# A change to a kernel

A Trainium2 kernel in raw Bass. Each change is traced through the code before it is run; then its result is given, and at the end why.

## The inputs

From the reference program:

~~~python
kernel_name = 'mk_adaln_d2_jaxref_r8_97fc39'
~~~

The reference program's inputs, by name, type and shape:

~~~text
L0_attn_x: float32 [4, 1024, 128]
L0_attn_norm1_g: float32 [128]
L0_attn_norm1_b: float32 [128]
L0_attn_qkv_w: float32 [384, 128]
L0_attn_proj_w: float32 [128, 128]
L0_attn_proj_b: float32 [128]
L0_attn_norm2_g: float32 [128]
L0_attn_norm2_b: float32 [128]
L0_attn_fc1_w: float32 [512, 128]
L0_attn_fc1_b: float32 [512]
L0_attn_fc2_w: float32 [128, 512]
L0_attn_fc2_b: float32 [128]
L0_ffn_shared_up: float32 [2, 64, 128]
L0_ffn_shared_down: float32 [2, 128, 64]
L0_ffn_routed_up: float32 [16, 64, 128]
L0_ffn_routed_down: float32 [16, 128, 64]
L0_ffn_router_w: float32 [16, 128]
L0_c: float32 [4, 128]
L0_wmod: float32 [128, 768]
L1_attn_ln_gamma: float32 [128]
L1_attn_ln_beta: float32 [128]
L1_attn_Wq: float32 [128, 1024]
L1_attn_Wk: float32 [128, 1024]
L1_attn_Wv: float32 [128, 1024]
L1_attn_Wo: float32 [1024, 128]
L1_ffn_gate_W: float32 [8, 128]
L1_ffn_w1_e: float32 [8, 128, 512]
L1_ffn_w3_e: float32 [8, 128, 512]
L1_ffn_w2_e: float32 [8, 512, 128]
L1_ffn_w1_s: float32 [8, 128, 64]
L1_ffn_w3_s: float32 [8, 128, 64]
L1_ffn_w2_s: float32 [8, 64, 128]
L1_c: float32 [4, 128]
L1_wmod: float32 [128, 768]
~~~

## The kernel

This version passes the check below. Parts that the changes do not touch are left out, as marked.

~~~python
from contextlib import ExitStack
import numpy as np
import concourse.bass as bass
from concourse import mybir
F32 = mybir.dt.float32
F32R = mybir.dt.float32r
BF16 = mybir.dt.bfloat16
ACT = mybir.ActivationFunctionType
ALU = mybir.AluOpType
AX = mybir.AxisListType
B, N, D = 4, 1024, 128
T = N // 128
HALF = 512
NHALF = N // HALF
TPH = T // NHALF
EPS_LN = 1e-5
EPS_ATTN = 1e-6
H0, DH0 = 16, 8
HID = 512
FC = HID // 128
E0, K0, SH0 = 16, 4, 2
CH0 = (E0 + SH0) // 2
H1, DH1 = 16, 64
PAIRS = H1 // 2
E1, K1N, F1 = 8, 2, 512
EX1 = E1 + 1
FCH = F1 // 128
UNITS = FCH * NHALF
WBUF = 2
NEXT = 1
RING = 4
NINV = 4
MODS = 6
GW = 16
NAUX = 32
MROW = 96
KEXACT = MROW + 2
ST_AT, EXP_AT, PV_AT, COPIED_AT, NORM_AT, UNIT_AT = 1, 1, RING, 1, 3, 2
ADD_AT, SUM_AT = 4, 2
MAX_TILES = [([], []), ([], []), ([], [0]), ([1], [2]), ([3], [4]), ([5], [6]), ([7], []), ([], [])]
C_IDENT, C_DIST, C_MASK, C_SLOPE = 0, 128, 256, 384
C_SELB = C_SLOPE + 2 * H1
C_SELD = C_SELB + (CH0 - 1) * 128
C_AUXQ = C_SELD + (EX1 + 1) * 128
C_END = C_AUXQ + N
def split12(x):
    x = x.astype(np.float32)
    c = (x * np.float32(4097)).astype(np.float32)
    hi = (c - (c - x)).astype(np.float32)
    return hi, (x - hi).astype(np.float32)
def cut8(x):
    return (x.astype(np.float32).view(np.uint32) & np.uint32(0xFFFF0000)).view(np.float32)
# ... lines 53 to 84 left out
LN_TAGS = ["a2", "b0", "c0", "c1", "d0"]
TR_TAGS = ["a1", "a2", "b0", "c1", "d0"]
BATCH_SEMS = (
# ... lines 88 to 103 left out
def network(nc, a):
    auxrows = nc.dram_tensor("auxrows", [H1, NAUX, N], F32).ap()
    ctx = ExitStack()
    with ctx:
        def sb(name, shape, dt=F32):
            return ctx.enter_context(nc.sbuf_tensor(name, shape, dt))
        S = {n: ctx.enter_context(nc.semaphore(n)) for n in BATCH_SEMS}
        first, last = S[BATCH_SEMS[0]].num, S[BATCH_SEMS[-1]].num
        assert last - first == len(BATCH_SEMS) - 1
        G = {n: ctx.enter_context(nc.semaphore(n)) for n in
# ... lines 114 to 142 left out
        hT = sb("hT", [128, N])
        A = sb("A", [128, 8, N])
# ... lines 145 to 147 left out
        mv = sb("mv", [128, T, 2])
        veps = sb("veps", [128, T])
        rstd = sb("rstd", [128, T])
        rmax = sb("rmax", [128, 3, T])
        rlog = sb("rlog", [128, T, GW])
        rexp = sb("rexp", [128, T, GW])
        prob = sb("prob", [128, 2, T, GW + 8])
        top8 = sb("top8", [128, T, 8])
        hit = sb("hit", [128, T, GW + 8])
        gate = sb("gate", [128, 3, T, GW])
        gparts = sb("gparts", [128, T, 3 * GW], BF16)
        grows = sb("grows", [128, N], BF16)
        whead = [sb(f"whead{s}", [128, 3 * DH1]) for s in range(2)]
        Ka = [sb(f"Ka{s}", [128, N], F32R) for s in range(2)]
        Kb = [sb(f"Kb{s}", [128, N], F32R) for s in range(2)]
        Qa = [sb(f"Qa{s}", [128, N], F32R) for s in range(2)]
        Qb = [sb(f"Qb{s}", [128, N], F32R) for s in range(2)]
        V1 = [sb(f"V1{s}", [128, T, DH1]) for s in range(2)]
        ones = sb("ones", [128, DH1])
        sinv = [sb(f"sinv{s}", [128, HALF]) for s in range(2)]
        pfull = sb("pfull", [128, RING, N])
        R = sb("R", [128, 6, N], F32R)
        opair = sb("opair", [128, N])
        spair = sb("spair", [128, N])
        small = opair[:, 0:256].rearrange("p (a b) -> p a b", b=128)
        mhalf = sb("mhalf", [128, NHALF, T])
        mneg = sb("mneg", [128, T])
        mparts = sb("mparts", [128, T, 2], BF16)
        wex = [sb(f"wex{i}", [128, 3 * F1]) for i in range(WBUF)]
        P = ctx.enter_context(nc.psum_tensor("P", [128, 8, HALF], F32))
        def tok_(t):
            return t.rearrange("p (t d) -> p t d", d=D)
# ... lines 180 to 192 left out
        def banks(i, n=2, rows=slice(0, 128)):
            return P[rows, i:i + n, :].rearrange("p a b -> p (a b)")
        def tiles(i):
            return P[:, i:i + 2, :].rearrange("p a (t d) -> p (a t) d", d=D)
        def half(t, i):
            return t[:, i * HALF:(i + 1) * HALF]
        def tok(t):
            return t.rearrange("p (t d) -> p t d", d=D)
        def over(v, shape):
            return v.unsqueeze(1).to_broadcast(shape)
        def col(v, n):
            return v.unsqueeze(2).to_broadcast([128, T, n])
        vpsum = P[:, 5, :].rearrange("p (t d) -> p t d", d=DH1)
        def bank_t(i, t):
            return P[:, i + t // TPH, (t % TPH) * D:(t % TPH + 1) * D]
        def end_batch(e, b):
            e.drain().then_inc(G["batch_ended"], 1)
            v = e.snap(b + 2) if not isinstance(b, int) else b + 2
            e.wait_ge(G["batch_open"], v)
            e.sem_inc(G["passed"], 1)
        block = ctx.enter_context(nc.Block())
        NLOAD = 11
        NSET, NPOOL = 2, 7
        @block.sync
        def _(sp):
            sp.dma_start(cT[:, :, :], a["cT"]).then_inc(G["modw_in"], 16)
            sp.dma_start(modb[:, :, :].rearrange("p a b -> p (a b)"), a["wmod"]).then_inc(G["modw_in"], 16)
            def load_rows(b):
                sp.dma_start(A[:, 5, :].rearrange("p (t d) -> p t d", d=D), a["x"][b]).then_inc(S["next_in"], 16)
            def load_mods(b):
                sp.dma_start(modnext, a["modrows"].rearrange("b (m d) -> b m d", d=D)[b, 0:2].partition_broadcast(128)).then_inc(S["next_mod"], 16)
# ... lines 224 to 237 left out
            def meet(v):
                sp.wait_ge(G["batch_ended"], v)
                sp.sem_inc(G["passed"], 1)
                sp.sem_clear(range(first, last + 1))
                sp.drain().then_inc(G["batch_open"], 1)
            sp.wait_ge(G["aux_kept"], 16)
            sp.wait_ge(G["modT_copied"], 7)
            sp.wait_ge(G["set_done"], NSET)
            sp.wait_ge(G["pool_set"], NPOOL)
            sp.wait_ge(S["next_in"], 16)
            sp.wait_ge(S["next_mod"], 16)
            meet(4)
            with sp.Fori(0, B) as b:
                v = sp.snap(b * 16 + 16)
                sp.wait_ge(G["x_out"], v)
                sp.sem_inc(G["passed"], 1)
                sp.dma_start(x[:, :, :], a["x"][b]).then_inc(S["x_in"], 16)
                sp.dma_start(modb[:, :, :], a["modrows"].rearrange("b (m d) -> b m d", d=D)[b].partition_broadcast(128)).then_inc(S["mod_in"], 16)
                def load_head(g, s):
                    sp.dma_start(whead[s][:, :], a["whead"][g]).then_inc(S[f"wh_in{s}"], 16)
                def load_aux(g, s):
                    sp.dma_start(Ka[s][64:96, :].bitcast(F32), auxrows[g]).then_inc(S[f"aux_in{s}"], 16)
                load_head(0, 0)
                load_head(1, 1)
                load_aux(0, 0)
                load_aux(1, 1)
                for e in range(WBUF):
                    sp.dma_start(wex[e][:, :], a["wex"][e]).then_inc(S[f"w1_in{e}"], 16)
                with sp.Fori(0, PAIRS - 1) as p:
                    va, vb = sp.snap(2 * p + 1), sp.snap(2 * p + 2)
                    ua, ub = sp.snap(2 * T * p + T + ST_AT), sp.snap(2 * T * p + 2 * T + ST_AT)
                    sp.wait_ge(S["v_mm"], va)
                    sp.sem_inc(G["passed"], 1)
                    load_head(2 * p + 2, 0)
                    sp.wait_ge(S["st_mm"], ua)
                    sp.sem_inc(G["passed"], 1)
                    load_aux(2 * p + 2, 0)
                    sp.wait_ge(S["v_mm"], vb)
                    sp.sem_inc(G["passed"], 1)
                    load_head(2 * p + 3, 1)
                    sp.wait_ge(S["st_mm"], ub)
                    sp.sem_inc(G["passed"], 1)
                    load_aux(2 * p + 3, 1)
                sp.wait_ge(S["o1_mm"], T)
                load_rows((b + 1) % B)
                load_mods((b + 1) % B)
                with sp.Fori(0, (EX1 - 1) // WBUF - 1) as r:
                    vs = [sp.snap(3 * (r * WBUF + i + 1)) for i in range(WBUF)]
                    for i in range(WBUF):
                        sp.wait_ge(S["w_low"], vs[i])
                        sp.sem_inc(G["passed"], 1)
                        sp.dma_start(wex[i][:, :], a["wex"][(r + 1) * WBUF + i]).then_inc(S[f"w1_in{i}"], 16)
# ... lines 290 to 302 left out
        def _(pool):
# ... lines 304 to 311 left out
            def front_root(r, nth):
                pool.wait_ge(S["f_eps"], 2 * r + nth)
                pool.tensor_tensor(rstd[:, 0:2], veps[:, 0:2], halfneg[:, 0:2], ALU.pow).then_inc(S["f_rstd"], 1)
# ... lines 315 to 323 left out
            with pool.Fori(0, B) as b:
                def scale(out, w, m, sem):
                    pool.tensor_tensor(out, w, over(modb[:, m, :], list(w.shape)), ALU.mult).then_inc(S[sem], 1)
# ... lines 327 to 329 left out
                def inverse_root(tag):
                    for i in range(NHALF):
                        ts = slice(i * TPH, (i + 1) * TPH)
                        pool.wait_ge(S["ln_eps"], NHALF * LN_TAGS.index(tag) + i + 1)
                        pool.tensor_tensor(rstd[:, ts], veps[:, ts], halfneg[:, ts], ALU.pow).then_inc(S["ln_rstd"], 1)
# ... lines 335 to 338 left out
                def add_head(s, n):
                    for j in range(1, T):
                        k = T * n + j
                        pool.wait_ge(S["exp_done"], k + 1 + EXP_AT)
                        if j == 1:
                            pool.wait_ge(S["sum_mm"], n - 1 + SUM_AT)
                            pool.tensor_tensor(psum8[s][:, :], pfull[:, 0, :], pfull[:, 1, :], ALU.add).then_inc(S["p_added"], 1)
                        else:
                            pool.wait_ge(S["p_added"], (T - 1) * n + j - 1 + ADD_AT)
                            pool.tensor_tensor(psum8[s][:, :], psum8[s][:, :], pfull[:, j % RING, :], ALU.add).then_inc(S["p_added"], 1)
                pool.sem_inc(S["p_added"], ADD_AT)
                pool.sem_inc(S["sum_mm"], SUM_AT)
# ... lines 351 to 354 left out
                def low_weights(n, q, m):
                    pool.wait_ge(S["w_high"], 3 * n + m + 1)
                    cols = slice(m * F1, (m + 1) * F1)
                    pool.tensor_tensor(wl[q][:, cols], wex[q][:, cols], wh[q][:, cols].bitcast(F32), ALU.subtract).then_inc(S["w_low"], 1)
                def expert(n, q, r=None):
                    for u in range(UNITS):
                        i = u % 2
                        if r is not None and u in (2, 6):
                            front_root(r, 1 if u == 2 else 2)
                        pool.wait_ge(S["silu_done"], n * UNITS + u + 1 + UNIT_AT)
                        if u == 0:
                            pool.wait_ge(S["gates_in"], n * NHALF + NHALF)
                        pool.wait_ge(S["gu_done"], n * UNITS + u - 1 + UNIT_AT)
                        pool.tensor_tensor(half(gsilu, i), half(silu, i), half(gatesb[q], i), ALU.mult).then_inc(S["silu_gated"], 1)
                        if NEXT < u <= NEXT + 3:
                            low_weights(n + 1, 1 - q, u - NEXT - 1)
# ... lines 371 to 379 left out
        def _(dve):
            tens = [128, T, D]
            cst = A[:, 0:5, :].rearrange("p a b -> p (a b)")
            def half_moments(tag, i, src):
                nth = NHALF * LN_TAGS.index(tag) + i
                for t in range(i * TPH, (i + 1) * TPH):
                    dve.bn_stats(stats[:, t, :], src[:, t, :]).then_inc(S["ln_moments"], 1)
                dve.wait_ge(S["ln_moments"], (2 * nth + 1) * TPH)
                for t in range(i * TPH, (i + 1) * TPH):
                    dve.bn_aggr(mv[:, t, :], stats[:, t, :]).then_inc(S["ln_moments"], 1)
                dve.wait_ge(S["ln_moments"], (2 * nth + 2) * TPH)
                ts = slice(i * TPH, (i + 1) * TPH)
                dve.tensor_scalar(veps[:, ts], mv[:, ts, 1], EPS_LN, None, ALU.add).then_inc(S["ln_eps"], 1)
            def half_norm(tag, i, src, dst):
                dve.wait_ge(S["ln_rstd"], NHALF * LN_TAGS.index(tag) + i + 1)
                for t in range(i * TPH, (i + 1) * TPH):
                    dve.tensor_scalar(dst[:, t, :], src[:, t, :], mv[:, t, 0:1], rstd[:, t:t + 1],
                                      ALU.subtract, ALU.mult).then_inc(S["ln_norm"], 1)
            def residual(dst, bank, src, i, sem):
                ts = slice(i * TPH, (i + 1) * TPH)
                dve.tensor_tensor(dst[:, ts, :], P[:, bank + i, :].rearrange("p (t d) -> p t d", d=D), src[:, ts, :], ALU.add).then_inc(S[sem], 1)
                dve.wait_ge(S[sem], i + 1)
            def hT_half(tag, bank, scale, bias):
                dve.wait_ge(S["turned"], NHALF * TR_TAGS.index(tag) + 1)
                dve.tensor_scalar(half(hT, 0), P[:, bank, :], scale, bias, ALU.mult, ALU.add).then_inc(S["hT_dve"], 1)
            def router(tag, n, k, bank, bank2, table, factor):
                logits = P[:, bank, 0:T * n].rearrange("p (t e) -> p t e", e=n)
# ... lines 407 to 441 left out
            def moments(src, r, nth):
                dve.sem_inc(G["passed"], 1)
                for i in range(2):
                    dve.bn_stats(stats[:, i, :], src[:, 2 * r + i, :]).then_inc(S["f_moments"], 1)
                dve.wait_ge(S["f_moments"], 8 * r + 4 * nth - 2)
                dve.sem_inc(G["passed"], 1)
                for i in range(2):
                    dve.bn_aggr(mv[:, i, :], stats[:, i, :]).then_inc(S["f_moments"], 1)
                dve.wait_ge(S["f_moments"], 8 * r + 4 * nth)
                dve.tensor_scalar(veps[:, 0:2], mv[:, 0:2, 1], EPS_LN, None, ALU.add).then_inc(S["f_eps"], 1)
            def scaled(dst, src, r, nth, sem):
                dve.wait_ge(S["f_rstd"], 2 * r + nth)
                for i in range(2):
                    dve.tensor_scalar(dst[:, 2 * r + i, :], src[:, 2 * r + i, :], mv[:, i, 0:1], rstd[:, i:i + 1],
                                      ALU.subtract, ALU.mult).then_inc(S[sem], 1)
# ... lines 457 to 473 left out
            def first_moments(src, nth):
                for t in range(T):
                    dve.bn_stats(stats[:, t, :], src[:, t, :]).then_inc(S["f_moments"], 1)
                dve.wait_ge(S["f_moments"], (2 * nth - 1) * T)
                for t in range(T):
                    dve.bn_aggr(mv[:, t, :], stats[:, t, :]).then_inc(S["f_moments"], 1)
                dve.wait_ge(S["f_moments"], 2 * nth * T)
                dve.tensor_scalar(veps[:, :], mv[:, :, 1], EPS_LN, None, ALU.add).then_inc(S["f_eps"], 1)
            def first_norm(dst, src, nth, sem):
                dve.wait_ge(S["f_rstd"], nth)
                for t in range(T):
                    dve.tensor_scalar(dst[:, t, :], src[:, t, :], mv[:, t, 0:1], rstd[:, t:t + 1],
                                      ALU.subtract, ALU.mult).then_inc(S[sem], 1)
# ... lines 487 to 538 left out
            with dve.Fori(0, B) as b:
# ... lines 540 to 572 left out
                for i in range(NHALF):
                    dve.wait_ge(S["proj_mm"], (i + 1) * TPH)
                    residual(x1, 4, h, i, "x1_done")
                    half_moments("a2", i, x1)
# ... lines 577 to 587 left out
                for i in range(NHALF):
                    dve.wait_ge(S["fc2_mm"], (i + 1) * TPH)
                    residual(x, 4, x, i, "xa_done")
                    half_moments("b0", i, x)
# ... lines 592 to 607 left out
                for i in range(NHALF):
                    half_norm("c0", i, x, xn)
                    ts = slice(i * TPH, (i + 1) * TPH)
                    part = [128, TPH, D]
                    dve.wait_ge(S["ln_norm"], LN_TAGS.index("c0") * T + (i + 1) * TPH)
                    dve.tensor_tensor(h[:, ts, :], xn[:, ts, :], over(modb[:, MODS + 1, :], part), ALU.mult).then_inc(S["modulated"], 1)
                    dve.wait_ge(S["modulated"], 2 * i + 1)
# ... lines 615 to 620 left out
                def invert(s, n, c):
                    if c == 0:
                        dve.wait_ge(S["s_copied"], n + 1)
                    cols = slice(c * HALF // NINV, (c + 1) * HALF // NINV)
                    dve.reciprocal(sinv[s][:, cols], sinv[s][:, cols]).then_inc(S["s_inv"], 1)
                def normed(s, n, p):
                    dve.wait_ge(S["s_inv"], (n + 1) * NINV)
                    dve.wait_ge(S["o_copied"], n + 1 + COPIED_AT)
                    for i in range(NHALF):
                        rows = slice(64 * i, 64 * i + 64)
                        dve.tensor_tensor(half(A[64 * s:64 * s + 64, p, :], i), ohead[s][rows, :], sinv[s][rows, :], ALU.mult).then_inc(S["o_norm"], 1)
                def prep(s, n, done=None, pair=None):
                    dve.wait_ge(S["st_mm"], T * (n - 1) + ST_AT if not (isinstance(n, int) and n == 0) else ST_AT)
                    dve.wait_ge(S["q_hi"], n + 1)
                    dve.tensor_tensor(Qb[s][0:64, :], banks(6, 2, slice(0, 64)), Qa[s][0:64, :].bitcast(F32), ALU.subtract).then_inc(S["q_lo"], 1)
                    dve.wait_ge(S["k_hi"], n + 1)
                    dve.tensor_tensor(Kb[s][64:128, :], banks(6, 2, slice(64, 128)), Ka[s][0:64, :].bitcast(F32), ALU.subtract).then_inc(S["k_lo"], 1)
                    for t in range(T):
                        for i in range(NHALF):
                            dve.wait_ge(S["max_mm"], (n * T + t) * NHALF + i + 1)
                            dve.tensor_reduce(mhalf[:, i, t:t + 1], P[:, 6 + i, :], AX.X, ALU.max, negate=True).then_inc(S["max_red"], 1)
                    dve.wait_ge(S["max_red"], (n + 1) * T * NHALF)
                    dve.tensor_tensor(mneg[:, :], mhalf[:, 0, :], mhalf[:, 1, :], ALU.min).then_inc(S["max_both"], 1)
# ... lines 644 to 661 left out
                for i in range(NHALF):
                    dve.wait_ge(S["o1_mm"], (i + 1) * TPH)
                    residual(x, 0, x, i, "xc_done")
                    half_moments("d0", i, x)
# ... lines 666 to 670 left out
                def low_unit(c, i):
                    dve.wait_ge(S["gu_high"], c + 1)
                    dve.wait_ge(S["downd_mm"], c - 1 + UNIT_AT)
                    dve.tensor_tensor(half(gul, i), half(gu, i), half(guh, i).bitcast(F32), ALU.subtract).then_inc(S["gu_low"], 1)
                def expert(n, r=None, parts=()):
                    for u in range(UNITS):
                        c, i = n * UNITS + u, u % 2
                        for at, part in parts:
                            if at == u:
                                front(r, part)
                        if not (isinstance(c, int) and c == 0):
                            low_unit(c - 1, 1 - i)
                        dve.wait_ge(S["w3_mm"], c + 1)
                        dve.wait_ge(S["silu_gated"], c + 1 + UNIT_AT)
                        dve.wait_ge(S["gu_low"], c - 1 + UNIT_AT)
                        dve.tensor_tensor(half(gu, i), P[:, 4 + i, :], half(gsilu, i), ALU.mult).then_inc(S["gu_done"], 1)
                dve.wait_ge(S["hT_high"], 1)
                dve.tensor_tensor(hTl[:, :], hT[:, :], hTh[:, :].bitcast(F32), ALU.subtract).then_inc(S["hT_low"], 1)
                dve.sem_inc(S["gu_done"], UNIT_AT)
                dve.sem_inc(S["gu_low"], UNIT_AT)
# ... lines 691 to 701 left out
        def _(act):
# ... lines 703 to 705 left out
            def hT_half(tag, bank, scale, bias):
                act.wait_ge(S["vec_copied"], 1)
                act.wait_ge(S["turned"], NHALF * TR_TAGS.index(tag) + 2)
                act.activation(half(hT, 1), P[:, bank + 1, :], ACT.Identity, bias=bias, scale=scale).then_inc(S["hT_act"], 1)
            act.wait_ge(G["set_done"], NSET)
            act.wait_ge(G["pool_set"], NPOOL)
            end_batch(act, -1)
            with act.Fori(0, B) as b:
# ... lines 714 to 718 left out
                act.wait_ge(S["o0_turned"], 2)
                act.activation(half(A[:, 7, :], 1), P[:, 7, :], ACT.Copy).then_inc(S["o0_done_a"], 1)
                hT_half("a2", 0, vecs[:, 2:3], vecs[:, 3:4])
                for u in range(FC * NHALF):
                    c, i = u // NHALF, u % NHALF
                    act.wait_ge(S["fc1_mm"], u + 1)
                    act.activation(half(A[:, c, :], i), P[:, 2 + u % 2, :], ACT.Gelu, bias=vecs[:, 4 + c:5 + c]).then_inc(S["fc1_act"], 1)
                hT_half("b0", 6, modv[:, 4:5], modv[:, 3:4])
                act.wait_ge(S["rb_sub"], 1)
                act.activation(rexp[:, :, 0:E0], rlog[:, :, 0:E0], ACT.Exp).then_inc(S["rb_exp"], 1)
                for u in range(CH0 * NHALF):
                    act.wait_ge(S["up_mm"], u + 1)
                    if u >= 4:
                        if u - 4 < NHALF:
                            act.wait_ge(S["downb_mm"], u - 4 + 1)
                        else:
                            act.wait_ge(S["up_gated"], u - 4 - NHALF + 1)
                    act.activation(A[:, (u % 4) // 2, (u % 2) * HALF:(u % 2 + 1) * HALF], P[:, 2 + u % 3, :], ACT.Gelu).then_inc(S["up_act"], 1)
                hT_half("c1", 6, vecs[:, 4 + FC:5 + FC], vecs[:, 5 + FC:6 + FC])
                def values(s, n):
                    act.wait_ge(S["v_mm"], n + 1)
                    act.wait_ge(S["pv_done"], PV_AT if isinstance(n, int) and n == 0 else T * (n - 1) + PV_AT)
                    act.activation(V1[s][:, :, :], vpsum, ACT.Copy).then_inc(S["v_in"], 1)
                def q_high(s, n):
                    act.wait_ge(S["st_mm"], ST_AT if isinstance(n, int) and n == 0 else T * (n - 1) + ST_AT)
                    act.wait_ge(S["qk_mm"], n + 1)
                    act.activation(Qa[s][0:64, :], banks(6, 2, slice(0, 64)), ACT.Copy).then_inc(S["q_hi"], 1)
                def k_high(s, n):
                    act.activation(Ka[s][0:64, :], banks(6, 2, slice(64, 128)), ACT.Copy).then_inc(S["k_hi"], 1)
                def q_again(s, n):
                    act.wait_ge(S["q_hi"], n + 1)
                    act.activation(Qb[s][64:128, :], Qa[s][0:64, :].bitcast(F32), ACT.Copy).then_inc(S["q_dup"], 1)
                def k_again(s, n):
                    act.wait_ge(S["k_hi"], n + 1)
                    act.activation(Kb[s][0:64, :], Ka[s][0:64, :].bitcast(F32), ACT.Copy).then_inc(S["k_dup"], 1)
                def sums(s, n):
                    act.wait_ge(S["sum_mm"], n + 1 + SUM_AT)
                    act.wait_ge(S["o_norm"], 2 * n - 2 + NORM_AT)
                    act.activation(sinv[s][:, :], P[:, 5, :], ACT.Copy).then_inc(S["s_copied"], 1)
                def maxima(s, n):
                    act.wait_ge(S["m_row"], n + 1)
                    act.activation(Qa[s][MROW:MROW + 2, :], banks(6, 2, slice(0, 2)), ACT.Copy).then_inc(S["m_in"], 1)
                def exps(k, j, n):
                    act.wait_ge(S["st_mm"], k + 1 + ST_AT)
                    act.wait_ge(S["pv_done"], k + 1 - RING + PV_AT)
                    if j % T >= RING:
                        act.wait_ge(S["p_added"], (T - 1) * n + max(j % T - RING, 1) + ADD_AT)
                    else:
                        act.wait_ge(S["p_added"], (T - 1) * (n - 1) + j % T + RING + ADD_AT)
                    act.activation(pfull[:, j % RING, :], banks(2 * (j % 2)), ACT.Exp, scale=DH1 ** -0.5).then_inc(S["exp_done"], 1)
                def outputs(s, n):
                    act.wait_ge(S["pv_done"], (n + 1) * T + PV_AT)
                    act.wait_ge(S["o_norm"], 2 * n - 2 + NORM_AT)
                    act.activation(ohead[s], P[:, 4, :], ACT.Copy).then_inc(S["o_copied"], 1)
                def pair(p, is_first, is_last):
                    for j in range(2 * T):
                        k, s, jj = 2 * T * p + j, j // T, j % T
                        n = 2 * p + s
                        ahead = not (is_last and s == 1)
                        behind = not (is_first and s == 0)
                        if ahead and jj == 0:
                            q_high(1 - s, n + 1)
                        if ahead and jj == T - 1:
                            maxima(1 - s, n + 1)
                            values(1 - s, n + 1)
                        if jj < T - 1:
                            exps(k + 1, jj + 1, n)
                        elif ahead:
                            exps(k + 1, 0, n + 1)
                        if ahead and jj == 0:
                            k_high(1 - s, n + 1)
                        if behind and jj == 0:
                            outputs(1 - s, n - 1)
                        if ahead and jj == 1:
                            q_again(1 - s, n + 1)
                        if ahead and jj == 2:
                            k_again(1 - s, n + 1)
                        if behind and jj == 3:
                            sums(1 - s, n - 1)
                act.sem_inc(S["exp_done"], EXP_AT)
                act.sem_inc(S["o_copied"], COPIED_AT)
                act.wait_ge(S["hT_act"], TR_TAGS.index("c1") + 1)
                q_high(0, 0)
                k_high(0, 0)
                values(0, 0)
                q_again(0, 0)
                k_again(0, 0)
                maxima(0, 0)
                exps(0, 0, 0)
                pair(0, True, False)
                with act.Fori(1, PAIRS - 1) as p:
                    pair(p, False, False)
                pair(PAIRS - 1, False, True)
                outputs(1, H1 - 1)
                sums(1, H1 - 1)
                hT_half("d0", 6, modv[:, MODS + 4:MODS + 5], modv[:, MODS + 3:MODS + 4])
                act.wait_ge(S["rd_sub"], 1)
                act.activation(rexp[:, :, 0:E1], rlog[:, :, 0:E1], ACT.Exp).then_inc(S["rd_exp"], 1)
                act.wait_ge(S["hT_dve"], len(TR_TAGS))
                act.wait_ge(S["hT_act"], len(TR_TAGS))
                act.activation(hTh[:, :], hT[:, :], ACT.Copy).then_inc(S["hT_high"], 1)
                def high_weights(n, q, m, loads):
                    act.wait_ge(S[f"w1_in{q}"], loads)
                    cols = slice(m * F1, (m + 1) * F1)
                    act.activation(wh[q][:, cols], wex[q][:, cols], ACT.Copy).then_inc(S["w_high"], 1)
                def gates(n, q):
                    for i in range(NHALF):
                        act.wait_ge(S["bcd_mm"], n * NHALF + i + 1)
                        act.activation(half(gatesb[q], i), P[:, 6 + i, :], ACT.Copy).then_inc(S["gates_in"], 1)
                def high_unit(c, i):
                    act.wait_ge(S["gu_done"], c + 1 + UNIT_AT)
                    act.wait_ge(S["downd_mm"], c - 1 + UNIT_AT)
                    act.activation(half(guh, i), half(gu, i), ACT.Copy).then_inc(S["gu_high"], 1)
                def expert(n, q, loads):
                    for u in range(UNITS):
                        c, i = n * UNITS + u, u % 2
                        act.wait_ge(S["w1_mm"], c + 1)
                        act.wait_ge(S["silu_gated"], c - 1 + UNIT_AT)
                        act.activation(half(silu, i), P[:, 2 + i, :], ACT.Silu).then_inc(S["silu_done"], 1)
                        if NEXT <= u < NEXT + 3:
                            high_weights(n + 1, 1 - q, u - NEXT, loads)
                        if not (isinstance(c, int) and c == 0):
                            high_unit(c - 1, 1 - i)
                        if u == UNITS - 2:
                            gates(n + 1, 1 - q)
# ... lines 844 to 854 left out
        def _(pe):
# ... lines 856 to 869 left out
            def turn(tag, bank):
                for t in range(T):
                    if tag in LN_TAGS:
                        pe.wait_ge(S["ln_norm"], LN_TAGS.index(tag) * T + t + 1)
                    tr = pe.transpose(bank_t(bank, t), xn[:, t, :], identf[:, :])
                    if t % TPH == TPH - 1:
                        tr.then_inc(S["turned"], 1)
                pe.wait_ge(S["hT_dve"], TR_TAGS.index(tag) + 1)
                pe.wait_ge(S["hT_act"], TR_TAGS.index(tag) + 1)
            def tile(t_, t):
                return t_[:, t * 128:(t + 1) * 128]
            def route(tag, n, w, bank):
                for t in range(T):
                    mm = pe.matmul(P[:, bank, t * n:(t + 1) * n], tile(hT, t), w, start=True, stop=True)
                mm.then_inc(S[f"{tag}_mm"], 1)
            def turn_gates(tag, bank):
                pe.wait_ge(S[f"{tag}_lo"], 1)
                rows = P[0:3 * GW, bank, :].bitcast(BF16)
                for t in range(T):
                    tr = pe.transpose(rows[:, t * 128:(t + 1) * 128], gparts[:, t, :], identb[:, :])
                tr.then_inc(S[f"{tag}_turned"], 1)
            def zero(bank):
                pe.matmul(P[:, bank, :], zerob[:, 0:128], zerob[:, :], start=True, stop=False)
            def close(bank):
                return pe.matmul(P[:, bank, :], zerob[:, 0:128], zerob[:, :], start=False, stop=True)
            pe.wait_ge(G["weights_in"], 16 * NLOAD)
            end_batch(pe, -1)
            with pe.Fori(0, B) as b:
                turn("a1", 0)
                for t in range(T):
                    pe.matmul(P[:, 2 + t // 2, (t % 2) * 2 * D:(t % 2 + 1) * 2 * D], tile(hT, t), wqkv0[:, D:3 * D],
                              start=True, stop=True).then_inc(S["k0_mm"], 1)
                for i in range(NHALF):
                    pe.matmul(P[:, i, :], wqkv0[:, 0:D], half(hT, i), start=True, stop=True).then_inc(S["q0_mm"], 1)
                pe.wait_ge(S["v0_copied"], 1)
                pe.wait_ge(S["k0_done"], 1)
# ... lines 906 to 917 left out
                for t in range(T):
                    pe.matmul(bank_t(0, t), tile(A[:, 0, :], t), small[:, 0, :], start=True, stop=True).then_inc(S["num_mm"], 1)
                for i in range(NHALF):
                    pe.wait_ge(S["o0_tok"], i + 1)
# ... lines 922 to 924 left out
                for t in range(T):
                    pe.wait_ge(S["o0_done" if t < TPH else "o0_done_a"], 1)
                    pe.matmul(bank_t(4, t), tile(A[:, 7, :], t), wproj[:, :], start=True, stop=True).then_inc(S["proj_mm"], 1)
                turn("a2", 0)
                for u in range(FC * NHALF):
                    c, i = u // NHALF, u % NHALF
                    if u >= 2:
                        pe.wait_ge(S["fc1_act"], u - 1)
                    pe.matmul(P[:, 2 + u % 2, :], wfc1[:, c * 128:(c + 1) * 128], half(hT, i), start=True, stop=True).then_inc(S["fc1_mm"], 1)
                pe.wait_ge(S["fc1_act"], FC * NHALF)
                pe.wait_ge(S["wfc2_scaled"], 1)
# ... lines 936 to 944 left out
                def up(u):
                    if u >= 3:
                        pe.wait_ge(S["up_act"], u - 2)
                    pe.matmul(P[:, 2 + u % 3, :], wup[:, u // NHALF, :], half(hT, u % 2), start=True, stop=True).then_inc(S["up_mm"], 1)
                def spread(u):
                    if u - NHALF >= 2:
                        pe.wait_ge(S["up_gated"], u - NHALF - 1)
                    pe.matmul(P[:, 5 + u % 2, :], selb[:, u // NHALF - 1, :], half(grows, u % 2), start=True, stop=True).then_inc(S["bcb_mm"], 1)
                def down(u):
                    if u < NHALF:
                        pe.wait_ge(S["up_act"], u + 1)
                    else:
                        pe.wait_ge(S["up_gated"], u - NHALF + 1)
                    f = A[:, (0 if u < NHALF else 2) + (u % 4) // 2, (u % 2) * HALF:(u % 2 + 1) * HALF]
                    for t in range(TPH):
                        mm = pe.matmul(bank_t(0, u % 2 * TPH + t), tile(f, t), wdowns[:, u // NHALF, :],
                                       start=False, stop=False)
                    mm.then_inc(S["downb_mm"], 1)
# ... lines 963 to 967 left out
                turn_gates("rb", 7)
                pe.wait_ge(S["rb_rows"], 1)
                spread(2)
                for u in range(2, CH0 * NHALF):
                    if u + 1 < CH0 * NHALF:
                        up(u + 1)
                        spread(u + 1)
                    down(u)
                    if u == CH0 * NHALF - 2:
                        close(0).then_inc(S["downb_end"], 1)
                close(1).then_inc(S["downb_end"], 1)
                turn("c1", 6)
                def project_v(s, n):
                    pe.wait_ge(S[f"wh_in{s}"], 8 * (n - s) + 16)
                    if not isinstance(n, int) or n > 1:
                        pe.wait_ge(S["s_copied"], n - 1)
                    for t in range(T):
                        mm = pe.matmul(P[:, 5, t * DH1:(t + 1) * DH1], tile(hT, t), whead[s][:, 2 * DH1:3 * DH1], start=True, stop=True)
                    mm.then_inc(S["v_mm"], 1)
                def project_qk(s, n):
                    pe.wait_ge(S[f"wh_in{s}"], 8 * (n - s) + 16)
                    if not isinstance(n, int) or n > 0:
                        pe.wait_ge(S["m_in"], n)
                    for i in range(NHALF):
                        mm = pe.matmul(P[:, 6 + i, :], whead[s][:, 0:2 * DH1], half(hT, i), start=True, stop=True)
                    mm.then_inc(S["qk_mm"], 1)
                def near(out, n, parts, stop):
                    for part in range(parts):
                        mm = pe.matmul(out, distr[:, :], diagr[:, 2 * n + part, :], start=False, stop=(stop and part == parts - 1))
                    return mm
                def max_tile(s, n, t):
                    if t == 0:
                        pe.wait_ge(S[f"aux_in{s}"], 8 * (n - s) + 16)
                        pe.wait_ge(S["k_lo"], n + 1)
                    for i in range(NHALF):
                        if t > 0:
                            pe.wait_ge(S["max_red"], (n * T + t) * NHALF + i - 1)
                        mine = i == t // TPH
                        mm = pe.matmul(P[:, 6 + i, :], tile(Qa[s][0:MROW, :], t), half(Ka[s][0:MROW, :], i), start=True, stop=not mine)
                        if mine:
                            mm = near(P[:, 6 + i, (t % TPH) * 128:(t % TPH + 1) * 128], n, 1, True)
                        mm.then_inc(S["max_mm"], 1)
                def turn_max(n):
                    pe.wait_ge(S["m_mid"], n + 1)
                    for t in range(T):
                        mm = pe.matmul(P[0:2, 6 + t // TPH, (t % TPH) * 128:(t % TPH + 1) * 128], mparts[:, t, :], identb[:, :], start=True, stop=True)
                    mm.then_inc(S["m_row"], 1)
                def scores(k, j, s, n):
                    if j == 0:
                        pe.wait_ge(S["m_in"], n + 1)
                        pe.wait_ge(S["q_dup"], n + 1)
                        pe.wait_ge(S["k_dup"], n + 1)
                    if not isinstance(k, int) or k > 0:
                        pe.wait_ge(S["exp_done"], k - 1 + EXP_AT)
                    bank = 2 * (j % 2)
                    for i in (1 - j // TPH, j // TPH):
                        pe.matmul(P[:, bank + i, :], tile(Ka[s][0:KEXACT, :], j), half(Qa[s][0:KEXACT, :], i), start=True, stop=False)
                        if i == j // TPH:
                            near(P[:, bank + i, (j % TPH) * 128:(j % TPH + 1) * 128], n, 2, False)
                        mm = pe.matmul(P[:, bank + i, :], tile(Kb[s], j), half(Qb[s], i), start=False, stop=True)
                    mm.then_inc(S["st_mm"], 1)
                def weigh(k, j, s, n):
                    pe.wait_ge(S["exp_done"], k + 1 + EXP_AT)
                    if j == 0:
                        pe.wait_ge(S["v_in"], n + 1)
                        pe.wait_ge(S["o_copied"], n + COPIED_AT)
                    for i in range(NHALF):
                        mm = pe.matmul(P[64 * i:64 * i + 64, 4, :], V1[s][:, j, :], half(pfull[:, j % RING, :], i), start=(j == 0), stop=(j == T - 1))
                    mm.then_inc(S["pv_done"], 1)
                def sum_head(s, n):
                    pe.wait_ge(S["p_added"], (T - 1) * (n + 1) + ADD_AT)
                    pe.wait_ge(S["v_in"], n + 2 if not (isinstance(n, int) and n == H1 - 1) else H1)
                    for i in range(NHALF):
                        mm = pe.matmul(P[64 * i:64 * i + 64, 5, :], ones[:, :], half(psum8[s], i), start=True, stop=True)
                    mm.then_inc(S["sum_mm"], 1)
                def pair(p, is_first, is_last):
                    for j in range(2 * T):
                        k, s, jj = 2 * T * p + j, j // T, j % T
                        n = 2 * p + s
                        ahead = not (is_last and s == 1)
                        behind = not (is_first and s == 0)
                        before, after = MAX_TILES[jj]
                        if ahead and jj == 0:
                            project_qk(1 - s, n + 1)
                        if ahead:
                            for t in before:
                                max_tile(1 - s, n + 1, t)
                        if jj < T - 1:
                            scores(k + 1, jj + 1, s, n)
                        if ahead:
                            for t in after:
                                max_tile(1 - s, n + 1, t)
                        if jj == 0 and behind:
                            weigh(k - 2, T - 2, 1 - s, n - 1)
                            weigh(k - 1, T - 1, 1 - s, n - 1)
                        elif jj % 2 == 0 and jj > 0:
                            weigh(k - 2, jj - 2, s, n)
                            weigh(k - 1, jj - 1, s, n)
                        if jj == 3 and behind:
                            sum_head(1 - s, n - 1)
                        if ahead and jj == T - 1:
                            turn_max(n + 1)
                            project_v(1 - s, n + 1)
                            scores(k + 1, 0, 1 - s, n + 1)
                pe.sem_inc(S["st_mm"], ST_AT)
                pe.sem_inc(S["pv_done"], PV_AT)
                project_qk(0, 0)
                project_v(0, 0)
                for t in range(T):
                    max_tile(0, 0, t)
                turn_max(0)
                scores(0, 0, 0, 0)
                pair(0, True, False)
                with pe.Fori(1, PAIRS - 1) as p:
                    pair(p, False, False)
                pair(PAIRS - 1, False, True)
                for j in (T - 2, T - 1):
                    weigh(T * (H1 - 1) + j, j, 1, H1 - 1)
                sum_head(1, H1 - 1)
                pe.wait_ge(S["wo_scaled"], 1)
                for t in range(T):
                    pe.wait_ge(S["o_norm"], 2 * H1 - 1 + t * NHALF // T + NORM_AT)
                    for c in range(PAIRS):
                        mm = pe.matmul(bank_t(0, t), tile(A[:, c, :], t), wos[:, c, :], start=(c == 0), stop=(c == PAIRS - 1))
                    mm.then_inc(S["o1_mm"], 1)
                turn("d0", 6)
                route("rd", E1, wgate[:, :], 2)
                zero(0)
                zero(1)
                turn_gates("rd", 3)
                pe.wait_ge(S["rd_rows"], 1)
                def spread_gate(n):
                    for i in range(NHALF):
                        if not isinstance(n, int) or n > 0:
                            pe.wait_ge(S["gates_in"], n * NHALF - NHALF + i + 1)
                        pe.matmul(P[:, 6 + i, :], seld[:, n, :], half(grows, i), start=True, stop=True).then_inc(S["bcd_mm"], 1)
                def parts(out, q, lo, high, low, starts, stops):
                    cols = slice(lo, lo + 128)
                    pe.matmul(out, wh[q][:, cols], high, start=starts, stop=False)
                    pe.matmul(out, wl[q][:, cols], high, start=False, stop=False)
                    return pe.matmul(out, wh[q][:, cols], low, start=False, stop=stops)
                def down_unit(c, q, u):
                    i = u % 2
                    pe.wait_ge(S["gu_low"], c + 1 + UNIT_AT)
                    parts(P[:, i, :], q, 2 * F1 + u // NHALF * 128, half(guh, i), half(gul, i), False, False).then_inc(S["downd_mm"], 1)
                def expert(n, q):
                    pe.wait_ge(S["w_low"], 3 * n + 3)
                    for u in range(UNITS):
                        c, f, i = n * UNITS + u, u // NHALF * 128, u % 2
                        pe.wait_ge(S["silu_done"], c - 1 + UNIT_AT)
                        parts(P[:, 2 + i, :], q, f, half(hTh, i), half(hTl, i), True, True).then_inc(S["w1_mm"], 1)
                        pe.wait_ge(S["gu_done"], c - 1 + UNIT_AT)
                        parts(P[:, 4 + i, :], q, F1 + f, half(hTh, i), half(hTl, i), True, True).then_inc(S["w3_mm"], 1)
                        if u >= 2:
                            down_unit(c - 2, q, u - 2)
# ... lines 1123 to 1142 left out
def kernel(**inputs):
# ... lines 1144 to 1149 left out
    def heads(w):
        return w.reshape(D, H1, DH1).transpose(1, 0, 2)
# ... lines 1152 to 1175 left out
    a = {n: nc.dram_tensor(f"in_{n}", v.shape, F32, kind="ExternalInput").ap() for n, v in arrays.items()}
    a["out"] = nc.dram_tensor("out_x", [B, 128, T, D], F32, kind="ExternalOutput").ap()
    a["modrows"] = nc.dram_tensor("modrows", [B, 2 * MODS * D], F32).ap()
# ... lines 1179 to 1182 left out
~~~

## The check

Each version is built for the chip and then run in the instruction-level simulator with its race detector on. The run must end, and the outputs must be finite and agree with the reference within bounds. A version can fail by a data race, a semaphore race, a deadlock, NaN or inf, wrong values, a read of memory that it has not written, or a refusal by the build. The simulator fills memory that was never written with NaN and refuses most reads of bytes that still belong to an earlier tile. The race detector takes semaphore waits and drains, with what follows from them, as order. Queue order serves between TensorE's matmuls and transposes, except in the row-tile case below; on another engine it does not order a compute instruction's write after an earlier compute instruction's read, whatever the distance. It also counts as data races, when nothing orders them, two engines on one PSUM bank and 32-partition quadrant, reads included; two matmuls from different row tiles of one tiling mode into one bank and quadrant; and two Pool instructions in which different Q7 cores both read or both write the same 16 partitions, the cores being counted from each operand's start partition. A wait on an engine's compute instruction covers its earlier compute instructions. Most reads of SBUF or PSUM bytes last written under another tensor's name are refused, padding included.

## Change 1, to the kernel above

~~~diff
--- before.py
+++ after.py
@@ -157,12 +157,13 @@
         gate = sb("gate", [128, 3, T, GW])
         gparts = sb("gparts", [128, T, 3 * GW], BF16)
         grows = sb("grows", [128, N], BF16)
-        whead = [sb(f"whead{s}", [128, 3 * DH1]) for s in range(2)]
+        wpair = sb("wpair", [128, 2, 3 * DH1])
+        whead = [wpair[:, s, :] for s in range(2)]
         Ka = [sb(f"Ka{s}", [128, N], F32R) for s in range(2)]
         Kb = [sb(f"Kb{s}", [128, N], F32R) for s in range(2)]
         Qa = [sb(f"Qa{s}", [128, N], F32R) for s in range(2)]
         Qb = [sb(f"Qb{s}", [128, N], F32R) for s in range(2)]
-        V1 = [sb(f"V1{s}", [128, T, DH1]) for s in range(2)]
+        V1 = sb("V1", [128, T, 2, DH1])
         ones = sb("ones", [128, DH1])
         sinv = [sb(f"sinv{s}", [128, HALF]) for s in range(2)]
         pfull = sb("pfull", [128, RING, N])
@@ -202,7 +203,7 @@
             return v.unsqueeze(1).to_broadcast(shape)
         def col(v, n):
             return v.unsqueeze(2).to_broadcast([128, T, n])
-        vpsum = P[:, 5, :].rearrange("p (t d) -> p t d", d=DH1)
+        vpsum = P[:, 5, :].rearrange("p (t s d) -> p t s d", s=2, d=DH1)
         def bank_t(i, t):
             return P[:, i + t // TPH, (t % TPH) * D:(t % TPH + 1) * D]
         def end_batch(e, b):
@@ -254,7 +255,7 @@
                 sp.dma_start(x[:, :, :], a["x"][b]).then_inc(S["x_in"], 16)
                 sp.dma_start(modb[:, :, :], a["modrows"].rearrange("b (m d) -> b m d", d=D)[b].partition_broadcast(128)).then_inc(S["mod_in"], 16)
                 def load_head(g, s):
-                    sp.dma_start(whead[s][:, :], a["whead"][g]).then_inc(S[f"wh_in{s}"], 16)
+                    sp.dma_start(whead[s], a["whead"][g]).then_inc(S[f"wh_in{s}"], 16)
                 def load_aux(g, s):
                     sp.dma_start(Ka[s][64:96, :].bitcast(F32), auxrows[g]).then_inc(S[f"aux_in{s}"], 16)
                 load_head(0, 0)
@@ -264,17 +265,15 @@
                 for e in range(WBUF):
                     sp.dma_start(wex[e][:, :], a["wex"][e]).then_inc(S[f"w1_in{e}"], 16)
                 with sp.Fori(0, PAIRS - 1) as p:
-                    va, vb = sp.snap(2 * p + 1), sp.snap(2 * p + 2)
+                    vb = sp.snap(2 * p + 2)
                     ua, ub = sp.snap(2 * T * p + T + ST_AT), sp.snap(2 * T * p + 2 * T + ST_AT)
-                    sp.wait_ge(S["v_mm"], va)
+                    sp.wait_ge(S["v_mm"], vb)
                     sp.sem_inc(G["passed"], 1)
                     load_head(2 * p + 2, 0)
+                    load_head(2 * p + 3, 1)
                     sp.wait_ge(S["st_mm"], ua)
                     sp.sem_inc(G["passed"], 1)
                     load_aux(2 * p + 2, 0)
-                    sp.wait_ge(S["v_mm"], vb)
-                    sp.sem_inc(G["passed"], 1)
-                    load_head(2 * p + 3, 1)
                     sp.wait_ge(S["st_mm"], ub)
                     sp.sem_inc(G["passed"], 1)
                     load_aux(2 * p + 3, 1)
@@ -735,10 +734,11 @@
                             act.wait_ge(S["up_gated"], u - 4 - NHALF + 1)
                     act.activation(A[:, (u % 4) // 2, (u % 2) * HALF:(u % 2 + 1) * HALF], P[:, 2 + u % 3, :], ACT.Gelu).then_inc(S["up_act"], 1)
                 hT_half("c1", 6, vecs[:, 4 + FC:5 + FC], vecs[:, 5 + FC:6 + FC])
-                def values(s, n):
-                    act.wait_ge(S["v_mm"], n + 1)
-                    act.wait_ge(S["pv_done"], PV_AT if isinstance(n, int) and n == 0 else T * (n - 1) + PV_AT)
-                    act.activation(V1[s][:, :, :], vpsum, ACT.Copy).then_inc(S["v_in"], 1)
+                def values(p, r):
+                    act.wait_ge(S["v_mm"], 2 * p + r + 1)
+                    if not isinstance(p, int) or p > 0:
+                        act.wait_ge(S["pv_done"], T * (2 * p - 1) + (r + 1) * TPH + PV_AT)
+                    act.activation(V1[:, r * TPH:(r + 1) * TPH, :, :], vpsum, ACT.Copy).then_inc(S["v_in"], 1)
                 def q_high(s, n):
                     act.wait_ge(S["st_mm"], ST_AT if isinstance(n, int) and n == 0 else T * (n - 1) + ST_AT)
                     act.wait_ge(S["qk_mm"], n + 1)
@@ -780,7 +780,8 @@
                             q_high(1 - s, n + 1)
                         if ahead and jj == T - 1:
                             maxima(1 - s, n + 1)
-                            values(1 - s, n + 1)
+                            if s == 1:
+                                values(p + 1, 0)
                         if jj < T - 1:
                             exps(k + 1, jj + 1, n)
                         elif ahead:
@@ -791,6 +792,8 @@
                             outputs(1 - s, n - 1)
                         if ahead and jj == 1:
                             q_again(1 - s, n + 1)
+                        if jj == 1 and s == 0 and not is_first:
+                            values(p, 1)
                         if ahead and jj == 2:
                             k_again(1 - s, n + 1)
                         if behind and jj == 3:
@@ -801,6 +804,7 @@
                 q_high(0, 0)
                 k_high(0, 0)
                 values(0, 0)
+                values(0, 1)
                 q_again(0, 0)
                 k_again(0, 0)
                 maxima(0, 0)
@@ -977,19 +981,23 @@
                         close(0).then_inc(S["downb_end"], 1)
                 close(1).then_inc(S["downb_end"], 1)
                 turn("c1", 6)
-                def project_v(s, n):
-                    pe.wait_ge(S[f"wh_in{s}"], 8 * (n - s) + 16)
-                    if not isinstance(n, int) or n > 1:
-                        pe.wait_ge(S["s_copied"], n - 1)
-                    for t in range(T):
-                        mm = pe.matmul(P[:, 5, t * DH1:(t + 1) * DH1], tile(hT, t), whead[s][:, 2 * DH1:3 * DH1], start=True, stop=True)
+                def project_v(p, r):
+                    if r == 0:
+                        pe.wait_ge(S["wh_in0"], 16 * p + 16)
+                        pe.wait_ge(S["wh_in1"], 16 * p + 16)
+                        if not isinstance(p, int) or p > 0:
+                            pe.wait_ge(S["s_copied"], 2 * p - 1)
+                    else:
+                        pe.wait_ge(S["v_in"], 2 * p + 1)
+                    for t in range(TPH):
+                        mm = pe.matmul(P[:, 5, t * D:(t + 1) * D], tile(hT, r * TPH + t), wpair[:, :, 2 * DH1:3 * DH1], start=True, stop=True)
                     mm.then_inc(S["v_mm"], 1)
                 def project_qk(s, n):
                     pe.wait_ge(S[f"wh_in{s}"], 8 * (n - s) + 16)
                     if not isinstance(n, int) or n > 0:
                         pe.wait_ge(S["m_in"], n)
                     for i in range(NHALF):
-                        mm = pe.matmul(P[:, 6 + i, :], whead[s][:, 0:2 * DH1], half(hT, i), start=True, stop=True)
+                        mm = pe.matmul(P[:, 6 + i, :], wpair[:, s, 0:2 * DH1], half(hT, i), start=True, stop=True)
                     mm.then_inc(S["qk_mm"], 1)
                 def near(out, n, parts, stop):
                     for part in range(parts):
@@ -1026,17 +1034,18 @@
                             near(P[:, bank + i, (j % TPH) * 128:(j % TPH + 1) * 128], n, 2, False)
                         mm = pe.matmul(P[:, bank + i, :], tile(Kb[s], j), half(Qb[s], i), start=False, stop=True)
                     mm.then_inc(S["st_mm"], 1)
-                def weigh(k, j, s, n):
+                def weigh(k, j, s, n, p):
                     pe.wait_ge(S["exp_done"], k + 1 + EXP_AT)
+                    if j % TPH == 0:
+                        pe.wait_ge(S["v_in"], 2 * p + j // TPH + 1)
                     if j == 0:
-                        pe.wait_ge(S["v_in"], n + 1)
                         pe.wait_ge(S["o_copied"], n + COPIED_AT)
                     for i in range(NHALF):
-                        mm = pe.matmul(P[64 * i:64 * i + 64, 4, :], V1[s][:, j, :], half(pfull[:, j % RING, :], i), start=(j == 0), stop=(j == T - 1))
+                        mm = pe.matmul(P[64 * i:64 * i + 64, 4, :], V1[:, j, s, :], half(pfull[:, j % RING, :], i), start=(j == 0), stop=(j == T - 1))
                     mm.then_inc(S["pv_done"], 1)
-                def sum_head(s, n):
+                def sum_head(s, n, p):
                     pe.wait_ge(S["p_added"], (T - 1) * (n + 1) + ADD_AT)
-                    pe.wait_ge(S["v_in"], n + 2 if not (isinstance(n, int) and n == H1 - 1) else H1)
+                    pe.wait_ge(S["v_in"], 2 * p + 2)
                     for i in range(NHALF):
                         mm = pe.matmul(P[64 * i:64 * i + 64, 5, :], ones[:, :], half(psum8[s], i), start=True, stop=True)
                     mm.then_inc(S["sum_mm"], 1)
@@ -1058,21 +1067,25 @@
                             for t in after:
                                 max_tile(1 - s, n + 1, t)
                         if jj == 0 and behind:
-                            weigh(k - 2, T - 2, 1 - s, n - 1)
-                            weigh(k - 1, T - 1, 1 - s, n - 1)
+                            weigh(k - 2, T - 2, 1 - s, n - 1, p)
+                            weigh(k - 1, T - 1, 1 - s, n - 1, p)
                         elif jj % 2 == 0 and jj > 0:
-                            weigh(k - 2, jj - 2, s, n)
-                            weigh(k - 1, jj - 1, s, n)
+                            weigh(k - 2, jj - 2, s, n, p)
+                            weigh(k - 1, jj - 1, s, n, p)
+                        if jj == 1 and s == 0 and not is_first:
+                            project_v(p, 1)
                         if jj == 3 and behind:
-                            sum_head(1 - s, n - 1)
+                            sum_head(1 - s, n - 1, p)
                         if ahead and jj == T - 1:
                             turn_max(n + 1)
-                            project_v(1 - s, n + 1)
+                            if s == 1:
+                                project_v(p + 1, 0)
                             scores(k + 1, 0, 1 - s, n + 1)
                 pe.sem_inc(S["st_mm"], ST_AT)
                 pe.sem_inc(S["pv_done"], PV_AT)
                 project_qk(0, 0)
                 project_v(0, 0)
+                project_v(0, 1)
                 for t in range(T):
                     max_tile(0, 0, t)
                 turn_max(0)
@@ -1082,8 +1095,8 @@
                     pair(p, False, False)
                 pair(PAIRS - 1, False, True)
                 for j in (T - 2, T - 1):
-                    weigh(T * (H1 - 1) + j, j, 1, H1 - 1)
-                sum_head(1, H1 - 1)
+                    weigh(T * (H1 - 1) + j, j, 1, H1 - 1, PAIRS - 1)
+                sum_head(1, H1 - 1, PAIRS - 1)
                 pe.wait_ge(S["wo_scaled"], 1)
                 for t in range(T):
                     pe.wait_ge(S["o_norm"], 2 * H1 - 1 + t * NHALF // T + NORM_AT)
~~~

### Trace

1. Hunks in order.
- SBUF: `whead` becomes two views of `wpair` [128, 2, 192]. `V1` becomes one tensor [128, 8, 2, 64] in place of two [128, 8, 64] tensors. Total bytes are equal.
- `vpsum`: bank 5 is viewed as [128, 4, 2, 64].
- `load_head`: the destination is `whead[s]`, a 2-D view.
- SP pair loop: the wait on `va` is gone. Both head loads follow one wait, `v_mm >= 2p+2`.
- ACT `values(p, r)`: one half of the token tiles, both heads; semaphores `v_mm`, `pv_done`, `v_in`. Calls are at s=1 jj=7 (r=0), s=0 jj=1 (r=1), and two in the prologue.
- PE `project_v(p, r)`: bank 5, waits on `wh_in0`, `wh_in1`, `s_copied`, `v_in`. `project_qk` reads `wpair[:, s, 0:128]`.
- PE `weigh` and `sum_head`: a new `p` argument and new `v_in` thresholds. Placement in `pair` and the prologue is changed.

2. Shapes. `project_v` uses the 128 columns of hT tile r*4+t as stationary operand. The moving operand is `wpair[:, :, 128:192]`, 2 x 64 = 128 elements per partition in SBUF. The output is `P[:, 5, t*128:(t+1)*128]`, 128 fp32; four of these fill the 2 KiB bank exactly. The moving view is [128, 2, 64] against a flat 128-wide output, so the counts agree. The printed lines do not show whether the builder insists on equal rank. `values` copies [128, 4, 2, 64] to `V1[:, r*4:(r+1)*4, :, :]` of the same shape. `weigh` reads `V1[:, j, s, :]`, 64 contiguous elements. The token tile and head agree with what was projected.

3. Counts. `v_mm` and `v_in` each get 2 per pair, 16 in all. `values(0,0)` waits `v_mm >= 1`, `values(0,1)` waits 2. In pair 0, `values(1,0)` waits 3; in pair 1, `values(1,1)` waits 4. In pair 7, `values(7,1)` waits 16. The call `values(8,0)` never happens, since `ahead` is false at s=1 of the last pair. These match.

4. Is V1, now a single buffer, overwritten while head 2p+1 still reads it? `values(p+1,0)` waits `pv_done >= 8(2p+1)+4+1`. With PV_AT = 1 that means weighs 0 to 3 of head 2p+1 are done, and it writes only tiles 0 to 3. `values(p,1)` waits `8(2p-1)+8+1 = 16p+1`: all of head 2p-1. For p=1 that is 17, reached by the two weighs at jj=0 of pair 1, before `project_v(1,1)` at jj=1. Closed by the `pv_done` line.

5. Is V1 read before it is written? `weigh` at j=0 waits `v_in >= 2p+1`; at j=4 it waits `2p+2`. Tiles 4 to 7 are first read at jj=6, after `values(p,1)` at jj=1. Ordered.

6. Bank 5. `project_v(p+1,0)` waits `s_copied >= 2p+1`, so heads 0 to 2p have had their sums copied. `project_v(p,1)` waits `v_in >= 2p+1`, the read of the first half. `sum_head(2p-1)` at s=0 jj=3 waits `v_in >= 2p+2`, the read of the second half.
The chain between two sums inside one pair is less direct: `sum_head(2p)` at s=1 jj=3 must follow the ACT copy of the sum of 2p-1. No `project_v` now lies between them. ACT issues `sums(1, 2p-1)` at s=0 jj=3, before its later exps. `sum_head(2p)` waits `p_added >= 7(2p+1)+4`, whose adds wait on `exp_done` for head 2p up to tile 7. The later of those exps, tiles 5 to 7, follow that copy on ACT, and a wait on a compute instruction covers the engine's earlier compute instructions. Closed. The tail `sum_head(15)` after `sums(0, 14)` closes the same way.

7. Deadlock in the prologue? PE: `project_qk(0,0)`, `project_v(0,0)`, then `project_v(0,1)` waiting `v_in >= 1`. ACT: `q_high`, `k_high`, `values(0,0)`, `values(0,1)`. None needs a later PE item. In a middle pair at jj=1, ACT runs `exps(k+1)`, `q_again`, `values(p,1)`; PE runs `scores(k+1)` and then `project_v(p,1)`. The only new PE wait there is on `values(p,0)`, made before `exps(k,0)`. No cycle.

8. SP loads and the weights' readers. Slot s is read by `project_v` and by `project_qk(s, n)`. For a middle trip p=3: SP waits `v_mm >= 8`, which is `project_v(3,1)` at s=0 jj=1 of pair 3. Slot 1's last query/key reader for head 7 is `project_qk(1, 7)` at s=0 jj=0 of pair 3, earlier on PE. Slot 0's is `project_qk(0, 6)` in pair 2. Both loads, heads 8 and 9, are safe there.

9. Does the same hold for p=0? In pair 0 `project_v(0, 1)` is not at jj=1 (`not is_first`); it is in the prologue. The PE order is:
- `project_qk(0, 0)`
- `project_v(0, 0)`, giving `v_mm` = 1
- `project_v(0, 1)`, giving `v_mm` = 2
- eight `max_tile(0, 0, t)`, `turn_max(0)`, `scores(0, 0, 0, 0)`
- `pair(0, True, False)`, whose jj=0 runs `project_qk(1, 1)`.
SP on trip 0 has `vb` = 2 and waits only `v_mm >= 2`. It then issues `load_head(2, 0)` and `load_head(3, 1)`. The second is a DMA write of head 3's weights over `wpair[:, 1, :]`. `project_qk(1, 1)` reads `wpair[:, 1, 0:128]` for head 1 and has not yet been issued.

10. Does any wait order those two? `project_qk(1, 1)` waits `wh_in1 >= 8*(1-1)+16 = 16`, which the first load already gave; it does not wait for 32. SP's `v_mm >= 2` covers PE work up to `project_v(0, 1)` only. SP's next wait, on `st_mm` (`ua`), stands after both loads. Nothing on either side orders the DMA write against the PE read. Before the change, `v_mm >= 2` meant `project_v(1, 1)` at jj=7 of pair 0, after `project_qk(1, 1)`, so the old threshold covered the read. The same number now signals a prologue event.

11. Slot 0 on trip 0: `load_head(2, 0)` follows `project_qk(0, 0)` and both value projections, so it is safe. Slot 1 is the only failing one, once per batch. The Trainium skill's DMA page puts a transfer's fixed cost near 2 us, while PE runs eight maximum tiles gated by `max_red` first. The overwrite probably lands before the read, so head 1's queries and keys would also be computed from head 3's weights.

12. Weighing. The unordered DMA write of `wpair` slot 1 against `project_qk(1, 1)` exists on every schedule and is met in pair 0 of the first batch. The wrong values would show only at the end of the run, behind the race. The V1 and bank 5 changes close. The only leftover doubt is the rank of the moving operand at build. The forecast is a data race.

Verdict before the run: it fails with a data race (chance of passing: 4 in 100).

### Result

The version failed with a data race.

~~~text
RaceCondition: Single-core race (core 0)
READ(wpair) without proper synchronization with prior op WRITE(wpair) that updates wh_in1 to 32, but this READ only waited on wh_in1 >= 16. The prior op is SDMA packets on HWDGE queue of SP (qSPDynamicHW) engines 0,1,2,3,4,5,6,7,8,9,10,11,12,13,14,15 (#27 on engine 0).
Prior Instruction I-132 :  SP DMACopy out=[dt.float32@wpair_set+192:[[384, 128], [1, 192]], R64[SP_bcreg0_lo:SP_bcreg0_hi]] in=[dt.float32@in_whead_set:R[SP_tmp_130][[192, 128], [1, 192]], R64[SP_bcreg0_lo:SP_bcreg0_hi]] queue=qSPDynamicHW mode=Copy oob_is_err=True cce_op=AluOpType.bypass single_packet=False ant_dge_precooked=True  update:S[wh_in1]+=16
Current Instruction I-3065 :  PE Matmult wait:S[m_in]>=1 out=[dt.float32@P_set+3072:[[4096, 128], [1, 512]]] in=[dt.float32@hT_set:[[1024, 128], [1, 512]], dt.float32@wpair_set+192:[[384, 128], [1, 128]]] start_tensor_calc=True stop_tensor_calc=True tile_size=(128, 128) tile_position=(0, 0) 
~~~

## Trying a fix

Steps 9 and 10 found it: I-132 is `load_head(3, 1)`, raising `wh_in1` to 32; I-3065 is `project_qk(1, 1)`, waiting only for 16. The slot 1 load needs a wait covering that read; `ua`, already there, comes after it in every pair.

~~~diff
--- before.py
+++ after.py
@@ -271,7 +271,7 @@
                     sp.sem_inc(G["passed"], 1)
                     load_head(2 * p + 2, 0)
-                    load_head(2 * p + 3, 1)
                     sp.wait_ge(S["st_mm"], ua)
                     sp.sem_inc(G["passed"], 1)
+                    load_head(2 * p + 3, 1)
                     load_aux(2 * p + 2, 0)
                     sp.wait_ge(S["st_mm"], ub)
~~~

On trip 0 `ua` is 9, reached by `scores(7, 7, 0, 0)` at jj=6, after `project_qk(1, 1)` at jj=0. The wait on `vb` still covers both value projections. The load's next reader is `project_v(p + 1, 0)` at s=1, jj=7, which needs nothing later from SP, so no cycle appears. Counts and space stay the same. The remaining risk is a second fault in V1 or bank 5 that the race hid; their waits recount as closed. Chance of passing: 90 in 100.

The patched version passed the check.

The run confirms that ordering `load_head(2 * p + 3, 1)` behind `ua` removes the race and that nothing hidden behind it fails in the simulator; the patched version was not run on a chip. It cures the fault. It gives up issuing both head loads after one wait and holds slot 1's until the eight score tiles of head 2p are done, which is later than the slot's earlier readers require. Moving `project_v(0, 1)` and `values(0, 1)` to jj=1 of pair 0 is another place, not run.

## Why change 1 failed

A DMA may overwrite a buffer that an engine other than its issuer reads only after a wait that covers its last reader; the Trainium skill's overview page says engines run independently and synchronise only through semaphores. In the passing kernel `v_mm >= 2` meant `project_v(1, 1)` at jj=7, later on PE than `project_qk(1, 1)`. A chip could compute head 1's queries and keys from head 3's weights (not run).

The trace in hindsight. The forecast was right. Steps 9 and 10 decided it, and they hold.

Step 4 is false in "8(2p+1)+4+1", "With PV_AT = 1", "8(2p-1)+8+1 = 16p+1" and "For p=1 that is 17". The code sets `PV_AT` to `RING`, which is 4, so the first wait is 8(2p+1)+4+4 and the second is 16p+4, or 20 at p=1. PE also adds `PV_AT` at the start, so the weighs covered are the same and the step still closes.

Step 11's "probably lands before the read" was a guess about timing; the message orders the write first in the simulated run. The patched version keeps the rank of the moving operand, so the doubt in steps 2 and 12 about the build is settled.

To carry over. When a prologue takes over an increment that a loop used to make, recheck on the first trip what each wait on that count proves, and list every reader of the buffer that the wait releases, here `project_qk` beside `project_v`.
